# A change to a kernel

A Trainium2 kernel in raw Bass for eight cores. Each change is traced through the code before it is run; then its result is given, and at the end why.

## The inputs

From the reference program:

~~~python
kernel_name = 'mk_prb_d1_jaxref_1024_7a6278'
def setup_inputs(seed: int = 0):
    np.random.seed(seed)
    _w = jnp.asarray
    def _L0_attn_setup():
        import jax, jax.numpy as jnp
        import numpy as np
        LN_EPS = 1e-05
        key = jax.random.key(seed)
        ks = jax.random.split(key, 6)
        B, L, H, N = (4, 4096, 1024, 64)
        x = jax.random.normal(ks[0], (B, L, H), dtype=jnp.float32)
        gamma = jnp.ones((H,), dtype=jnp.float32)
        beta = jnp.zeros((H,), dtype=jnp.float32)
        LR = jax.random.normal(ks[1], (N,), dtype=jnp.float32)
        LI = jax.random.normal(ks[2], (N,), dtype=jnp.float32)
        CR = jax.random.normal(ks[3], (H, N), dtype=jnp.float32)
        CI = jax.random.normal(ks[4], (H, N), dtype=jnp.float32)
        D = jax.random.normal(ks[5], (H,), dtype=jnp.float32)
        return {'x': x, 'gamma': gamma, 'beta': beta, 'LR': LR, 'LI': LI, 'CR': CR, 'CI': CI, 'D': D}
    _L0_attn_in = _L0_attn_setup()
    def _L0_ffn_setup():
        import jax, jax.numpy as jnp
        import numpy as np
        B, S, H = (4, 2048, 1024)
        F = 4096
        E = 8
        JITTER_EPS = 0.01
        def _sparse_mixer_top2(scores, jitter_eps):
            vals, idx = jax.lax.top_k(scores, 2)
            neg_inf = -jnp.inf
            m1 = vals[:, :1]
            factor1 = jnp.maximum(jnp.abs(scores), m1)
            mask1 = (m1 - scores) / factor1 > 2 * jitter_eps
            p1 = jax.nn.softmax(jnp.where(mask1, neg_inf, scores), axis=-1)
            mult1 = jnp.take_along_axis(p1, idx[:, :1], axis=-1)[:, 0]
            m2 = vals[:, 1:2]
            factor2 = jnp.maximum(jnp.abs(scores), m2)
            mask2 = (m2 - scores) / factor2 > 2 * jitter_eps
            top1_onehot = jnp.arange(scores.shape[-1])[None, :] == idx[:, :1]
            s2 = jnp.where(top1_onehot, neg_inf, scores)
            p2 = jax.nn.softmax(jnp.where(mask2, neg_inf, s2), axis=-1)
            mult2 = jnp.take_along_axis(p2, idx[:, 1:2], axis=-1)[:, 0]
            return (mult1, mult2, idx)
        key = jax.random.key(seed)
        k0, k1, k2, k3, k4 = jax.random.split(key, 5)
        hidden_states = jax.random.normal(k0, (B, S, H), dtype=jnp.float32)
        gate_w = jax.random.normal(k1, (E, H), dtype=jnp.float32) * 0.02
        w1 = jax.random.normal(k2, (E, F, H), dtype=jnp.float32) * 0.02
        w2 = jax.random.normal(k3, (E, H, F), dtype=jnp.float32) * 0.02
        w3 = jax.random.normal(k4, (E, F, H), dtype=jnp.float32) * 0.02
        return {'hidden_states': hidden_states, 'gate_w': gate_w, 'w1': w1, 'w2': w2, 'w3': w3}
    _L0_ffn_in = _L0_ffn_setup()
    _d = {
        "L0_attn_x": _L0_attn_in["x"],
        "L0_attn_gamma": _L0_attn_in["gamma"],
        "L0_attn_beta": _L0_attn_in["beta"],
        "L0_attn_LR": _L0_attn_in["LR"],
        "L0_attn_LI": _L0_attn_in["LI"],
        "L0_attn_CR": _L0_attn_in["CR"],
        "L0_attn_CI": _L0_attn_in["CI"],
        "L0_attn_D": _L0_attn_in["D"],
        "L0_ffn_gate_w": _L0_ffn_in["gate_w"],
        "L0_ffn_w1": _L0_ffn_in["w1"],
        "L0_ffn_w2": _L0_ffn_in["w2"],
        "L0_ffn_w3": _L0_ffn_in["w3"],
    }
    _x0 = _d["L0_attn_x"]
    _d["L0_attn_x"] = jax.random.normal(jax.random.fold_in(jax.random.key(seed), 1), (1, 16384, 1024), dtype=_x0.dtype)
    del _x0
    return _d
~~~

## The kernel

This version passes the check below. Parts that the changes do not touch are left out, as marked.

~~~python
import math
import numpy as np
import concourse.bass as bass
import concourse.mybir as mybir
from concourse.bass_utils import run_bass_kernel_spmd
F32 = mybir.dt.float32
BF16 = mybir.dt.bfloat16
I32 = mybir.dt.int32
AF = mybir.ActivationFunctionType
OP = mybir.AluOpType
H = 1024
L = 16384
NCORE = 8
LC = L // NCORE
T = 128
NOWN = LC // T
NPRE = (L - LC) // T
GRP = 16
NGRP = NPRE // GRP
NPAIR = NPRE // 2
CAP = 576
# ... lines 22 to 24 left out
TILE_ROWS = (128, 128, 128, 128, 64)
NTT = len(TILE_ROWS)
FULL = 4 * T
# ... lines 28 to 34 stand in the diff
FAR_SLOT = 32
NST = 64
E = 8
F = 4096
NF = F // 128
NBLK = 24
NSLOT = 40
EPS = 1e-5
JIT2 = 0.02
TWO_PI = float(np.float32(2.0 * math.pi))
TWO_PI_ERR = float(np.float64(TWO_PI) - 2.0 * math.pi)
# ... lines 46 to 59 stand in the diff
    places = []
    for s in range(E * NSLOT):
# ... lines 62 to 90 left out
    slot = last + 1
    y_slot = []
    for i in range(2 * NOWN + 1):
        pe.setdefault(slot, []).append(("half", i))
        if i > 0:
            e = slot if slot % NSLOT >= NF else slot + 1
            act.setdefault(e, []).append(("y", i - 1))
            y_slot.append(e)
# ... lines 99 to 105 stand in the diff
            last = put("u", (j + 1, h), 0)
        slot = last if last % NSLOT >= NF else last + 1
    pool = {}
    for j in range(NOWN):
# ... lines 110 to 113 left out
        else:
            i = r // 2 + 9
            i = 13 if i < 13 else i
            where, ready = (q, i), q * NSLOT + 2 * (i - 9) + 2
            if i >= NBLK:
# ... lines 119 to 125 stand in the diff
    d_x = nc.dram_tensor("x_shift", [L, H], F32, kind="ExternalInput").ap()
    d_mask = nc.dram_tensor("mask_pre", [128, NPRE], F32, kind="ExternalInput").ap()
    d_xt = nc.dram_tensor("x_ownT", [NXT, 128, 4096], F32, kind="ExternalInput").ap()
    d_gw = nc.dram_tensor("gate_w", [128, 64], F32, kind="ExternalInput").ap()
    d_w13 = nc.dram_tensor("w13", [E, 16, 128, 4096], F32, kind="ExternalInput").ap()
    d_w2 = nc.dram_tensor("w2", [E, 8, 128, 4096], F32, kind="ExternalInput").ap()
    d_c = nc.dram_tensor("C_rows", [128, 1024], F32, kind="ExternalInput").ap()
# ... lines 133 to 136 left out
    d_out = nc.dram_tensor("out", [LC + CAP, H], F32, kind="ExternalOutput").ap()
    d_xn = nc.dram_tensor("xn_rows", [LC + CAP, H], BF16, kind="Internal").ap()
    d_list = nc.dram_tensor("expert_lists", [E * LSTR + CAP, 2], F32, kind="Internal").ap()
    DVE_STEPS, PE_STEPS, ACT_STEPS, POOL_STEPS = plan()
    A = nc.alloc_sbuf_tensor
    RINGF = A("RINGF", [128, 8 * 2048], F32)
    HTF = A("HTF", [128, 16 * CAP], F32)
    XT = A("XT", [128, 8 * CAP], BF16)
    ROWB = A("ROWB", [128, NTT * H], BF16)
    YBB = A("YBB", [128, NTT * H], F32)
# ... lines 147 to 149 left out
    ENTRY = A("ENTRY", [128, NOWN * 4], F32)
    SLOTI = A("SLOTI", [128, 2 * NOWN], I32)
    PASSI = A("PASSI", [128, 64], I32)
# ... lines 153 to 159 stand in the diff
    OWNS = A("OWNS", [128, 64], F32)
    PST = A("PST", [128, 64], F32)
# ... lines 162 to 164 left out
    WRK = A("WRK", [128, 4608], F32)
# ... lines 166 to 168 left out
    RING = [RINGF[:, i * 2048:(i + 1) * 2048].bitcast(BF16) for i in range(8)]
    HT = HTF[:, :].bitcast(BF16)
    ROWS = [ROWB[:, i * H:(i + 1) * H] for i in range(NTT)]
    YB = [YBB[:, i * H:(i + 1) * H] for i in range(NTT)]
    TT = XPX[:, :].bitcast(BF16)[:, 0:3 * H]
    CC = XPX[:, :].bitcast(BF16)[:, 3 * H:5 * H]
# ... lines 175 to 181 stand in the diff
    SB = [SSB[:, i * 512:(i + 1) * 512] for i in range(3)]
    R1, NB1, R2 = (OWNS[:, i * 16:(i + 1) * 16] for i in range(3))
    WB = WRK[:, :].bitcast(BF16)
    XP = [GB, BB, WRK[:, 0:H], WRK[:, H:2 * H]]
# ... lines 186 to 193 stand in the diff
    RP = GBB[:, :]
    KF = GBB[:, 0:H]
    PTMP = WRK[:, 0:H]
    C1F = WRK[:, H:2 * H]
    CSTG = SSB[:, 0:H]
# ... lines 199 to 201 left out
    FAF, FBF, FP, LK, ONESF = (WRK[:, 3904 + i * 128:4032 + i * 128] for i in range(5))
    GATEF = WRK[:, 4544:4608]
    ONEHOT, BEFORE, ONES = (ROUTEB[:, i * 128:(i + 1) * 128] for i in range(3))
    RSC = [RSCB[:, i * 128:(i + 1) * 128] for i in range(10)]
    SCORES, ORDER, KEEP2, NEAR2 = (SSB[:, 1024 + i * 128:1152 + i * 128] for i in range(4))
    GATEC, GSUM, ANG = X0[:, 0:64], X0[:, 64:72], X0[:, 72:200]
# ... lines 208 to 210 left out
    CONSTI, CONSTF = X0[:, 504:532].bitcast(I32), X0[:, 532:560]
# ... lines 212 to 215 left out
    CHUNKW = X0[:, 856:976].bitcast(BF16)
    PICK = X0[:, 1024:2048].bitcast(BF16)
    PS = [nc.alloc_psum_tensor(f"PSF{i}", [128, 512], F32) for i in range(8)]
    LA, LB, LQR, LQS, SGN, WCOL, NPI, PAR = (LAM[:, i:i + 1] for i in range(8))
    TMP = [LAM[:, 8 + i:9 + i] for i in range(11)]
    def pow_a(k):
        return LAM[:, 20 + k:21 + k]
# ... lines 223 to 269 left out
        scale = o3(R1).broadcast_to([128, NOWN, E])
# ... lines 271 to 365 left out
        for step in (1, 2, 4):
# ... lines 367 to 429 left out
    def own_scales(v, lo, hi):
# ... lines 431 to 440 left out
        v.tensor_mul(OT[:, 0:n], OV[:, 0:n], OY[:, 0:n])
# ... lines 442 to 455 stand in the diff
            v.tensor_mul(TMP[1], pow_s(k), pow_s(k))
            v.scalar_tensor_tensor(pow_s(k + 1), pow_a(k), 2.0, pow_s(k), OP.mult, OP.mult)
# ... lines 458 to 460 left out
    def unit_column(v, col, top):
        v.memset(col[0:64], top)
        v.memset(col[64:128], 1.0 - top)
# ... lines 464 to 484 left out
    cur = [0, 1, 2]
    def advance(v, h, k, add):
        src, dst = SB[cur[h]], SB[cur[2]]
# ... lines 488 to 491 left out
        cur[h], cur[2] = cur[2], cur[h]
        return v.drain()
    SEM_NAMES = (
# ... lines 495 to 499 left out
        "lags", "taps_mm", "taps", "wave_tr", "resp_mm", "resp_ev",
# ... lines 501 to 507 stand in the diff
        "adds_settled", "adds_done") + tuple("tail_%d" % q for q in range(E + NX)) \
        + ("extra_list",) + tuple("own_x_%d" % j for j in range(NOWN // 2)) \
# ... lines 510 to 512 left out
    sm = {n: nc.alloc_semaphore(n) for n in SEM_NAMES}
    def unit(q, f, c):
        return (q * NF + f) * 2 + c
# ... lines 516 to 518 left out
        return q * 16 + 2 * n + pair + 1
# ... lines 520 to 531 stand in the diff
        return sm["list_in" if q < E else "extra_list"]
    def lists_in(q):
        return 16 * E if q < E else 16 * (q - E + 1)
# ... lines 535 to 540 left out
    def entry(eng, reg, col):
        eng.reg_load(reg, PASSI[0:1, col:col + 1])
        return reg
    def in_order(eng, reg, body, i=0):
# ... lines 545 to 548 left out
    def load_list(eng, q, row):
        rows = d_list[row:row + NTT * T, :] if isinstance(row, int) else d_list[bass.ds(row, NTT * T), :]
        eng.dma_start(out=LISTB[:, q * 2 * NTT:(q + 1) * 2 * NTT].rearrange("p (t w) -> p t w", w=2),
                      in_=rows.rearrange("(t p) w -> p t w", p=128)).then_inc(list_sem(q), 16)
# ... lines 553 to 581 stand in the diff
        def prefix_loads(kind, first, count):
            for c in range(count):
                if c >= NXP:
                    sp.wait_ge(sm[kind + "_x"], c - NXP + 1)
                sp.dma_start(out=XP[c % NXP], in_=d_x[(first + c) * T:(first + c + 1) * T, :]).then_inc(
                    sm["%s_in_%d" % (kind, c % NXP)], 16)
            sp.wait_ge(sm[kind + "_x"], count)
        sp.wait_ge(sm["far"], 1)
# ... lines 590 to 592 left out
        sp.dma_start(out=GB, in_=d_gamma.unsqueeze(0).partition_broadcast(128)).then_inc(sm["gb_in"], 16)
        sp.dma_start(out=BB, in_=d_beta.unsqueeze(0).partition_broadcast(128)).then_inc(sm["gb_in"], 16)
        for j in range(NOWN):
            if j >= 2:
                sp.wait_ge(sm["u_rdy"], 2 * (j - 1))
            sp.dma_start(out=NR[j % 2], in_=d_xn[j * T:(j + 1) * T, :]).then_inc(sm["nr_%d" % (j % 2)], 16)
        sp.wait_ge(sm["extra_tab"], 1)
        def extra(sp, i):
            load_list(sp, E + i, sp.value_load(PASSI[0:1, 48 + i:49 + i]))
# ... lines 602 to 609 stand in the diff
        sp.wait_ge(sm["adds_settled"], E)
    def gpsimd_prog(g):
        g.dma_start(out=DROW, in_=d_D.unsqueeze(0)).then_inc(sm["d_in"], 16)
        g.dma_start(out=MASKB[:], in_=d_mask).then_inc(sm["mask_in"], 16)
# ... lines 614 to 620 stand in the diff
        g.affine_select(IDF[:], IDF[:], [[-1, 128]], OP.is_equal, 0.0, base=0,
                        channel_multiplier=1).then_inc(sm["ident_done"], 1)
        g.affine_select(IDB[:], IDB[:], [[-1, 128]], OP.is_equal, 0.0, base=0,
                        channel_multiplier=1).then_inc(sm["ident_done"], 1)
        g.affine_select(BEFORE, BEFORE, [[1, 128]], OP.is_gt, 0.0, base=0,
                        channel_multiplier=-1).then_inc(sm["order_mat"], 1)
        ids = ENTRY[:, :].bitcast(I32).rearrange("p (j k w) -> p j k w", k=2, w=2)
        for k in range(2):
            g.iota(ids[:, :, k, 0:1], [[T, NOWN], [1, 1]], base=0, channel_multiplier=1).then_inc(sm["token_ids"], 1)
        g.iota(XROW[:, 0:32], [[256, 16], [1, 2]], base=0, channel_multiplier=2)
        g.iota(XROW[:, 32:48], [[256, 8], [1, 2]], base=0, channel_multiplier=2).then_inc(sm["token_ids"], 1)
# ... lines 632 to 636 left out
        def load_block(q, i, e):
            b = q * NBLK + i
            was, wi = (b - 8) // NBLK, (b - 8) % NBLK
            if b >= 8 and wi < 16:
                g.wait_ge(sm["gu_mm"], unit(was, 2 * wi + 1, 1) + 1)
            elif b >= 8:
                g.wait_ge(sm["dn_mm"], down_pair(was, wi - 16, 1))
            if b < 8:
                g.wait_ge(sm["sc_mm"], b // 2 + 1)
            if e is not None:
                src = d_w13[e, i] if i < 16 else d_w2[e, i - 16]
                g.dma_start(out=RING[b % 8], in_=src).then_inc(ring_sem(b), 16)
                return
            table = (d_w13 if i < 16 else d_w2).rearrange("e i p (h c) -> (e i p h) c", h=2)
            for h in range(2):
                c = (q - E) * 2 * NBLK + 2 * i + h
                g.indirect_dma_start(
                    out=RING[b % 8][:, h * 2048:(h + 1) * 2048], out_offset=None, in_=table,
                    in_offset=bass.IndirectOffsetOnAxis(ap=XROW[:, c:c + 1], axis=0)).then_inc(ring_sem(b), 16)
        def gather_rows(q):
            if q == 0:
                g.wait_ge(sm["ids0"], 1)
# ... lines 659 to 664 stand in the diff
                if q > 0:
                    at = LISTB[0:n, (q * NTT + t) * 2:(q * NTT + t) * 2 + 1].bitcast(I32)
# ... lines 667 to 682 left out
        def settle_adds(q):
# ... lines 684 to 686 left out
            g.sem_inc(sm["adds_settled"], 1)
        own_added = [0]
        def add_ready(q, i):
            for j in POOL_STEPS.get((q, i), ()):
                g.wait_ge(sm["y_ev"], 2 * (j + 1))
                g.dma_start(out=d_out[j * T:(j + 1) * T, :], in_=YT[j % 2],
                            accum_op=OP.add).then_inc(sm["y_add_%d" % (j % 2)], 16)
                own_added[0] += 1
        def settle_own():
            for b in range(2):
# ... lines 697 to 709 stand in the diff
        started = 8
        for n in range(2 * NOWN):
# ... lines 712 to 719 left out
        g.wait_ge(sm["scattered"], 16 * 2 * NOWN)
# ... lines 721 to 723 left out
        for q in range(E):
            for i in range(NBLK):
                add_ready(q, i)
                if q > 0 or i >= started:
# ... lines 728 to 735 stand in the diff
                    gather_rows(q + 1)
# ... lines 737 to 750 left out
        in_order(g, nx, extra)
# ... lines 752 to 758 stand in the diff
        s.wait_ge(sm["lam_in"], 16)
# ... lines 760 to 764 left out
        s.activation(FA, FAF, AF.Identity)
        s.activation(FB, FBF, AF.Identity)
# ... lines 767 to 774 stand in the diff
        def normal(j):
            s.wait_ge(sm["own_st"], sum(1 for lo, hi in STATS if lo <= j))
            b = j % OWN_ROWS
            if j >= OWN_ROWS:
                s.wait_ge(sm["xn_st_%d" % b], 16 * (j // OWN_ROWS))
            s.activation(OWNROW[b], XOWN[j], AF.Identity, bias=NB1[:, j:j + 1],
# ... lines 781 to 786 stand in the diff
        s.wait_ge(sm["pass_tab"], 1)
        nx = s.alloc_register("extra_passes")
        far = s.alloc_register("far_groups")
        def norm(kind, n):
# ... lines 791 to 794 left out
            s.activation(NB[k], XP[n % NXP], AF.Identity, bias=PST[:, 44 + k:45 + k],
                         scale=PST[:, 40 + k:41 + k]).then_inc(sm[kind + "_x"], 1)
        def far_groups():
            for n in range(NFAR):
                norm("far", n)
# ... lines 800 to 818 left out
        def between(slot):
            for step, n in ACT_STEPS.get(slot, ()):
# ... lines 821 to 824 left out
                if step == "y":
# ... lines 826 to 828 left out
                        s.wait_ge(sm["y_add_%d" % (j % 2)], 16 * (j // 2))
# ... lines 830 to 836 stand in the diff
            n = TILE_ROWS[k]
            w = (q * NTT + k) * 2 + 1
            return s.activation(YB[k][0:n, qq * 256:(qq + 1) * 256], down_out(qq, k), AF.Identity,
                                scale=LISTB[0:n, w:w + 1])
        def experts(s, q):
            for f in range(NF):
                for c in range(2):
                    u = unit(q, f, c)
                    s.wait_ge(sm["gu_mm"], u + 1)
# ... lines 846 to 849 left out
                                 AF.Silu).then_inc(sm["silu"], 1)
# ... lines 851 to 865 stand in the diff
                            weigh(q, qq, k).then_inc(sm["dn_ev"], 1)
# ... lines 867 to 873 left out
    def tensor_prog(t):
# ... lines 875 to 920 left out
        far = t.alloc_register("far_groups")
# ... lines 922 to 933 left out
        def inverse(i, flipped):
            t.wait_ge(sm["prod"], i + 1)
# ... lines 936 to 947 stand in the diff
            u = UB[j % 2][:, h * 512:(h + 1) * 512]
            t.wait_ge(sm["u_rdy"], 2 * j + h + 1)
            if 0 < i < 2 * NOWN - 1:
                t.wait_ge(sm["st_ev"], min(i, 2 * NOWN - 2))
            t.matmul(PS[4][:, :], FA, u, start=True, stop=True, skip_group_check=True)
            mm = t.matmul(PS[5][:, :], FB, u, start=True, stop=True, skip_group_check=True)
            if j + 1 < NOWN:
                mm = t.matmul(PS[6][:, :], A1T, u, start=True, stop=True, skip_group_check=True)
            mm.then_inc(sm["fwd_mm"], 1)
        def prefix_pair(kind, p):
            for c in (2 * p, 2 * p + 1):
# ... lines 959 to 963 left out
                for h in range(2):
# ... lines 965 to 972 stand in the diff
                t.wait_ge(sm["c_in"], 16)
# ... lines 974 to 984 left out
            if step == "gm":
# ... lines 986 to 988 left out
                for i in range(GRP):
                    mm = t.matmul(PS[6][:, 256:256 + NGRP], ATAB[:, i * 128:(i + 1) * 128], masks[:, i, :],
                                  start=(i == 0), stop=(i == GRP - 1), skip_group_check=True)
                mm.then_inc(sm["gm_mm"], 1)
            if step == "taps":
                t.wait_ge(sm["lags"], 1)
                t.wait_ge(sm["cs_ev"], 2)
                t.matmul(PS[4 + n][:, :], LK, C1F[:, n * 512:(n + 1) * 512], start=True,
                         stop=True).then_inc(sm["taps_mm"], 1)
# ... lines 998 to 1006 stand in the diff
                    table_step(step, n)
                if step == "pair":
                    prefix_pair("pre", n)
                if step == "half":
                    if n > 0:
                        inverse(n - 1, flipped)
# ... lines 1013 to 1020 stand in the diff
        def gate_up_unit(q, f, c, n):
            b = q * NBLK + f // 2
            u = unit(q, f, c)
            o = CHUNK[c][0]
            for m in range(2):
                for hc in range(8):
                    w = ((f % 2) * 16 + m * 8 + hc) * 128
                    mm = t.matmul(PS[unit_bank(u) + m][:, 0:n], RING[b % 8][:, w:w + 128],
# ... lines 1029 to 1031 left out
        def gate_up(q):
            for f in range(NF):
# ... lines 1034 to 1036 left out
                for c in range(2):
# ... lines 1038 to 1055 left out
                    with t.Else():
                        with t.If_cmp(rows, MIDWIDTH, comp_op="IS_LE"):
                            gate_up_unit(q, f, c, MIDWIDTH - CHUNK[c][0]).then_inc(sm["gu_mm"], 1)
                        with t.Else():
                            gate_up_unit(q, f, c, CHUNK[c][1]).then_inc(sm["gu_mm"], 1)
                if q < E:
                    between(q * NSLOT + f, NTT * (q + 1))
        def project(q, n, k):
            b = q * NBLK + 16 + n
            rows_k = TILE_ROWS[k]
            for i in range(16):
                f = (n % 2) * 16 + i
                opens = f == 0 and k % 2 == 0
                mm = t.matmul(down_out(n // 2, k), HT[:, f * CAP + k * T:f * CAP + k * T + rows_k],
# ... lines 1070 to 1080 stand in the diff
                b = q * NBLK + 16 + n
                qq = n // 2
                t.wait_ge(ring_sem(b), ring_full(b))
                if n == 0:
                    t.wait_ge(sm["gmul"], unit(q, NF - 1, 0) + 1)
                if n == 1:
                    t.wait_ge(sm["gmul"], unit(q, NF - 1, 1) + 1)
                if n % 2 == 0 and qq >= 2:
                    t.wait_ge(sm["dn_ev"], 16 * q + 4 * (qq - 1))
                if q < E:
                    with t.If_ne(wide, 0):
                        short_tile(q, n)
                    if n % 2 == 1:
                        with t.Else():
                            t.sem_inc(sm["tail_mm"], 1)
                else:
                    short_tile(q, n)
                for pair in range(2):
                    if n == 0 and pair == 1:
                        t.wait_ge(sm["gmul"], unit(q, NF - 1, 1) + 1)
                    if n % 2 == 0 and qq >= 1 and pair == 0:
                        t.wait_ge(sm["tail_ev"], 4 * q + qq)
                    if n % 2 == 0 and qq >= 1 and pair == 1:
                        t.wait_ge(sm["dn_ev"], 16 * q + 4 * (qq - 1) + 2)
                    project(q, n, 2 * pair)
                    project(q, n, 2 * pair + 1).then_inc(sm["dn_mm"], 1)
                if q + 1 < E and n in FLIPS:
                    done = inverses[q * NSLOT + NF + n]
                    if done > 0:
                        t.wait_ge(sm["y_ev"], done)
                    flip_rows(t, q + 1, FLIPS.index(n))
# ... lines 1112 to 1132 left out
    def vector_prog(v):
# ... lines 1134 to 1210 left out
        def own_stats(lo, hi):
            for j in range(lo, hi):
                v.wait_ge(sm["own_x_%d" % (j // 2)], 32)
                v.bn_stats(BSO[:, j * 12:j * 12 + 6], XOWN[j][:, 0:512])
                v.bn_stats(BSO[:, j * 12 + 6:j * 12 + 12], XOWN[j][:, 512:1024])
            v.drain()
            for j in range(lo, hi):
                v.bn_aggr(MVO[:, 2 * j:2 * j + 2], BSO[:, j * 12:j * 12 + 12])
            v.drain()
            own_scales(v, lo, hi).then_inc(sm["own_st"], 1)
# ... lines 1221 to 1237 left out
        v.drain().then_inc(sm["flag"], 1)
        own_stats(*STATS[1])
# ... lines 1240 to 1252 stand in the diff
        first_places(v, RSC[8]).then_inc(sm["places"], 1)
        for half in range(2):
# ... lines 1255 to 1260 left out
        v.drain().then_inc(sm["far"], 1)
        near_tops(v).then_inc(sm["nears"], 1)
        far = v.alloc_register("far_groups")
# ... lines 1264 to 1307 left out
        def far_groups():
            for p in range(NFAR // 2):
                for k in range(4):
                    pair_step("far", "stat%d" % k, p)
                if p % 8 == 7:
# ... lines 1313 to 1339 stand in the diff
                if n == 0:
                    v.tensor_copy(FP[0:64, 0:1], LA[0:64])
                    v.tensor_copy(FP[64:128, 0:1], LB[64:128])
                    v.drain()
                for k in range(n, min(n + 2, 7)):
                    double(v, FP, 0, 1 << k, 1 << k, k)
            if step == "lags":
# ... lines 1347 to 1356 stand in the diff
                v.tensor_copy(PST[:, 48:48 + NGRP], PS[6][:, 256:256 + NGRP]).then_inc(sm["gm_ev"], 1)
# ... lines 1358 to 1364 left out
            if step == "kfd":
                v.wait_ge(sm["d_in"], 16)
                v.tensor_add(KF[0:1], KF[0:1], DROW)
# ... lines 1368 to 1374 stand in the diff
                if step == "group":
                    group_step("pre", 0, n, NGRP - 1)
                if step == "affine":
                    if n == 0:
                        v.wait_ge(sm["gb_in"], 32)
                    hs = slice(n * 512, (n + 1) * 512)
                    src, dst = SB[cur[n]], SB[cur[2]]
# ... lines 1382 to 1386 left out
                if step == "u":
                    j, h = n
                    hs = slice(h * 512, (h + 1) * 512)
# ... lines 1390 to 1392 left out
                    v.scalar_tensor_tensor(tmp, NR[j % 2][:, hs], R2[:, j:j + 1], GB[:, hs], OP.mult, OP.mult)
# ... lines 1394 to 1424 stand in the diff
                    o, n = CHUNK[c]
                    v.tensor_mul(HT[:, f * CAP + o:f * CAP + o + n],
                                 SILT[:, (u % 2) * 320:(u % 2) * 320 + n],
# ... lines 1428 to 1434 stand in the diff
                    take_rows(q + 1, FLIPS.index(k))
# ... lines 1436 to 1512 left out
~~~

## The check

Each version is built for the chip and then run in the instruction-level simulator with its race detector on. The run must end, and the outputs must be finite and agree with the reference within bounds. A version can fail by a data race, a semaphore race, a deadlock, NaN or inf, wrong values, a read of memory that it has not written, or a refusal by the build. The simulator fills memory that was never written with NaN and refuses most reads of bytes that still belong to an earlier tile.

## Change 1, to the kernel above

~~~diff
--- before.py
+++ after.py
@@ -28,7 +28,7 @@
 NX = 7
 NXT = 4
 OWN_ROWS = 9
-STATS = ((0, 8), (8, 14), (14, 16))
+STATS = ((0, 8), (8, 12), (12, 16))
 FLIPS = (1, 2, 3, 4, 5)
 NXP = 4
 NFAR = NPRE - GRP
@@ -46,14 +46,16 @@
 HALF_PI = 0.5 * math.pi
 PI_C = float(np.float32(math.pi))
 MAGIC = float(0x5F3759DF)
-DVE_TABLES = {2: ("c1f", 0), 3: ("c1f", 1), 4: ("cc", 0), 5: ("rp", 0), 6: ("rp", 2), 7: ("rp", 4), 8: ("rp", 6),
-              9: ("rp", 8), 10: ("rp", 9), 11: ("rp", 10), 12: ("fp", 0), 13: ("fp", 2), 14: ("fp", 4), 15: ("fp", 6),
-              16: ("lags", 0), 18: ("gm", 0), 21: ("kf", 0), 22: ("kfd", 0)}
-PE_TABLES = {1: ("cs", 0), 13: ("rpt", 0), 14: ("rpt", 1), 17: ("gm", 0), 18: ("taps", 0), 19: ("taps", 1),
-             24: ("resp", 0), 25: ("resp", 1), 26: ("resp", 2), 27: ("resp", 3)}
-ACT_TABLES = {15: ("pow", 0), 16: ("pow", 2), 26: ("resp", 0), 28: ("resp", 1)}
+DVE_TABLES = {2: ("c1f_a", 0), 3: ("c1f_b", 0), 4: ("c1f_a", 1), 5: ("c1f_b", 1), 6: ("cc_1", 0), 7: ("cc_2", 0),
+              8: ("rp_0", 0), 9: ("rp", 0), 10: ("rp", 2), 11: ("rp", 4), 12: ("rp_one", 6), 13: ("rp_one", 7),
+              14: ("rp_one", 8), 15: ("rp_lo", 9), 16: ("rp_hi", 9), 17: ("rp_lo", 10), 18: ("rp_hi", 10),
+              19: ("fp", 0), 20: ("fp", 2), 21: ("fp", 4), 22: ("fp", 6), 23: ("lags", 0), 25: ("gm", 0),
+              28: ("kf", 0), 29: ("kfd", 0)}
+PE_TABLES = {1: ("cs", 0), 19: ("rpt", 0), 20: ("rpt", 1), 24: ("gm", 0), 25: ("taps", 0), 26: ("taps", 1),
+             29: ("resp", 0), 30: ("resp", 1)}
+ACT_TABLES = {21: ("pow", 0), 22: ("pow", 2), 30: ("resp", 0), 31: ("resp", 1)}
 def room(slot):
-    if slot <= FAR_SLOT:
+    if slot < FAR_SLOT + 5:
         return 0
     return 1 if slot % NSLOT < NF else 2
 def plan():
@@ -99,7 +101,7 @@
         if i == 2 * NOWN:
             break
         j, h = i // 2, i % 2
-        for name in ("prod_a", "prod_b", "prod_s"):
+        for name in ("prod_a", "prod_b", "prod_c", "prod_s", "prod_t"):
             last = put(name, i, slot + 1)
         if j + 1 < NOWN:
             put("state", i, 0)
@@ -119,7 +121,7 @@
                 where, ready = (q + 1, i - NBLK), e
         pool.setdefault(where, []).append(j)
         assert j + 2 >= NOWN or ready + 2 <= y_slot[2 * (j + 2)], (j, ready, y_slot[2 * (j + 2)])
-    assert slot < E * NSLOT
+    assert slot < E * NSLOT and min(pool) >= (1, 7)
     return steps, pe, act, pool
 def build_program():
     nc = bass.Bass("TRN2", target_bir_lowering=False)
@@ -153,7 +155,7 @@
     XROW = A("XROW", [128, NX * 48], I32)
     LISTB = A("LISTB", [128, (E + NX) * NTT * 2], F32)
     ATAB = A("ATAB", [128, GRP * 128], BF16)
-    FT = A("FT", [128, 8 * 128], BF16)
+    FT = A("FT", [128, 6 * 128], BF16)
     XPX = A("XPX", [128, 3584], F32)
     GBB = A("GBB", [128, 2 * H], F32)
     SSB = A("SSB", [128, 3 * 512], F32)
@@ -175,7 +177,7 @@
     XOWN = [HTF[:, i * H:(i + 1) * H] for i in range(9)] + YB + [XPX[:, 2560:3584], WRK[:, 2048:3072]]
     XTG = [RINGF[:, g * 4096:(g + 1) * 4096] for g in range(NXT)]
     X0 = XT[:, :].bitcast(F32)
-    A1T, FA, FB, IA, IAN, IB, GP, GQ = (FT[:, i * 128:(i + 1) * 128] for i in range(8))
+    A1T, FA, FB, IA, IB, GS = (FT[:, i * 128:(i + 1) * 128] for i in range(6))
     T1, T2, T4 = (TT[:, i * H:(i + 1) * H] for i in range(3))
     C1, C2 = CC[:, 0:H], CC[:, H:2 * H]
     GB, BB = GBB[:, 0:H], GBB[:, H:2 * H]
@@ -186,8 +188,8 @@
     NB = [WB[:, 4096 + i * H:4096 + (i + 1) * H] for i in range(4)]
     NR = [WB[:, i * H:(i + 1) * H] for i in range(2)]
     UB = [WB[:, 2048 + i * H:2048 + (i + 1) * H] for i in range(2)]
-    PR = [WB[:, 4096 + i * 512:4096 + (i + 1) * 512] for i in range(4)]
-    PQ = [WB[:, 6144 + i * 512:6144 + (i + 1) * 512] for i in range(2)]
+    EVEN, ODD, STATE = (WB[:, 4096 + i * 512:4096 + (i + 1) * 512] for i in range(3))
+    PT = [WRK[:, 2816:3328], XPX[:, 2560:3072], XPX[:, 3072:3584]]
     YT = [ATAB[:, :].bitcast(F32), WRK[:, 3584:4608]]
     OWNROW = ROWS + [GBB[:, :].bitcast(BF16)[:, i * H:(i + 1) * H] for i in range(OWN_ROWS - NTT)]
     SCT = XPX[:, 1024:1536]
@@ -442,14 +444,17 @@
         v.drain()
         v.tensor_mul(R2[:, js], OT[:, 0:n], OY[:, 8:8 + n])
         return v.drain()
-    def double(v, tab, lo, hi, m, k):
-        src, dst = tab[:, lo:lo + m], tab[:, hi:hi + m]
-        t = PTMP[:, 0:m]
+    def double_cross(v, tab, lo, m, k):
+        src, t = tab[:, lo:lo + m], PTMP[:, 0:m]
         v.tensor_scalar(t[0:64], src[64:128], pow_s(k)[0:64], None, OP.mult)
         v.tensor_scalar(t[64:128], src[0:64], pow_s(k)[64:128], None, OP.mult)
         v.drain()
-        v.scalar_tensor_tensor(dst, src, pow_a(k), t, OP.mult, OP.add)
-        v.drain()
+    def double_sum(v, tab, lo, hi, m, k):
+        v.scalar_tensor_tensor(tab[:, hi:hi + m], tab[:, lo:lo + m], pow_a(k), PTMP[:, 0:m], OP.mult, OP.add)
+        v.drain()
+    def double(v, tab, lo, hi, m, k):
+        double_cross(v, tab, lo, m, k)
+        double_sum(v, tab, lo, hi, m, k)
     def square_powers(v):
         for k in range(11):
             v.tensor_mul(TMP[0], pow_a(k), pow_a(k))
@@ -501,7 +506,7 @@
         "flag", "flag_mm", "far", "pre_st", "pre_x", "pre_mm", "pre_grp",
         "far_st", "far_x", "far_mm", "far_grp", "gb_in",
         "nr_0", "nr_1", "u_rdy", "fwd_mm", "prod", "st_ev", "inv_mm", "y_ev", "y_add_0", "y_add_1",
-        "base_0", "base_1", "base_2", "base_3", "list_in", "row_0", "row_1", "row_2", "row_3", "row_4",
+        "base", "list_in", "row_0", "row_1", "row_2", "row_3", "row_4",
         "xt_tr", "xt_ev",
         "ring_0", "ring_1", "ring_2", "ring_3", "ring_4", "ring_5", "ring_6", "ring_7",
         "gu_mm", "silu", "gmul", "dn_mm", "dn_ev", "tail_mm", "tail_ev", "added",
@@ -520,12 +525,10 @@
     def down_bank(qq, j):
         return (3 * qq + j) % 4
     def down_out(qq, k):
-        n = TILE_ROWS[k]
-        bank = PS[down_bank(qq, 0 if k == 4 else 1 + k // 2)]
-        return bank[0:n, (k % 2) * 256:(k % 2) * 256 + 256]
-    BASE = ((14, 15, 0, 1, 2), (3, 4, 5), (6, 7, 8), (9, 10, 11, 12, 13))
-    def base_stored(eng, part):
-        eng.wait_ge(sm["base_%d" % part], 16 * len(BASE[part]))
+        bank = PS[down_bank(qq, 1 + k // 2)]
+        return bank[:, (k % 2) * 256:(k % 2) * 256 + 256]
+    def short_out(qq, odd):
+        return PS[down_bank(qq, 0)][64 * odd:64 * odd + 64, 0:256]
     def flip_bank(q, k):
         return PS[2 if q == 0 and k % 2 == 1 else 7][:, :].bitcast(BF16)
     def list_sem(q):
@@ -553,29 +556,30 @@
     def sync_prog(sp):
         sp.dma_start(out=GATEF, in_=d_gw).then_inc(sm["gate_in"], 16)
         def load_own(j):
-            sp.dma_start(out=XOWN[j], in_=d_x[(NPRE + j) * T:(NPRE + j + 1) * T, :]).then_inc(sm["own_x_%d" % (j // 2)], 16)
-        for j in range(8):
+            sp.dma_start(out=XOWN[j], in_=d_x[(NPRE + j) * T:(NPRE + j + 1) * T, :]).then_inc(
+                sm["own_x_%d" % (j // 2)], 16)
+        for j in range(12):
             load_own(j)
         for g in range(NXT):
             sp.dma_start(out=XTG[g], in_=d_xt[g]).then_inc(sm["xt_in_%d" % g], 16)
         sp.wait_ge(sm["empty_ids"], 1)
         sp.wait_ge(sm["empty_w"], 1)
         sp.dma_start(out=d_list.rearrange("(c s) w -> c (s w)", s=CAP), in_=EMPTY).then_inc(sm["empty_stored"], 16)
-        for j in range(8, NOWN):
+        for j in range(12, NOWN):
             load_own(j)
+        for j in range(NOWN):
+            b = j % OWN_ROWS
+            sp.wait_ge(sm["own_n"], j + 1)
+            sp.dma_start(out=d_xn[j * T:(j + 1) * T, :], in_=OWNROW[b]).then_inc(sm["xn_st_%d" % b], 16)
         sp.wait_ge(sm["pad_zero"], 1)
         for t in range(NTT):
             n = TILE_ROWS[t]
             sp.dma_start(out=d_xn[LC + t * T:LC + t * T + n, :],
                          in_=CC[0:n, 0:H]).then_inc(sm["pad_stored"], 16)
         for j in range(NOWN):
-            b = j % OWN_ROWS
-            sp.wait_ge(sm["own_n"], j + 1)
-            sp.dma_start(out=d_xn[j * T:(j + 1) * T, :], in_=OWNROW[b]).then_inc(sm["xn_st_%d" % b], 16)
-        for part in range(4):
-            for j in BASE[part]:
-                sp.wait_ge(sm["own_x_%d" % (j // 2)], 32)
-                sp.dma_start(out=d_out[j * T:(j + 1) * T, :], in_=XOWN[j]).then_inc(sm["base_%d" % part], 16)
+            sp.wait_ge(sm["gu_mm"], unit(0, 3 * j // 2 + 1, 1) + 1)
+            sp.dma_start(out=d_out[j * T:(j + 1) * T, :],
+                         in_=d_x[(NPRE + j) * T:(NPRE + j + 1) * T, :]).then_inc(sm["base"], 16)
         sp.wait_ge(sm["resp_mm"], 4)
         nx = sp.alloc_register("extra_passes")
         far = sp.alloc_register("far_groups")
@@ -602,8 +606,7 @@
             sp.wait_ge(list_sem(E + i), lists_in(E + i))
         in_order(sp, nx, extra)
         sp.wait_ge(sm["adds_done"], 1)
-        for part in range(4):
-            base_stored(sp, part)
+        sp.wait_ge(sm["base"], 16 * NOWN)
         for b in range(2):
             sp.wait_ge(sm["y_add_%d" % b], 16 * NOWN // 2)
         sp.wait_ge(sm["added"], 64 * E)
@@ -614,7 +617,7 @@
         g.iota(ANG[:, :].bitcast(I32), [[1, 128]], base=0, channel_multiplier=0)
         g.iota(CONSTI[:, 0:6], [[T, 6]], base=1, channel_multiplier=0)
         g.iota(CONSTI[:, 6:22], [[1, NOWN]], base=0, channel_multiplier=0)
-        g.iota(CONSTI[:, 22:27], [[T, 5]], base=LC, channel_multiplier=1)
+        g.iota(CONSTI[:, 22:27], [[T, 5]], base=0, channel_multiplier=1)
         g.iota(CONSTI[:, 27:28], [[1, 1]], base=0, channel_multiplier=1)
         g.iota(KI32[:, 0:1], [[1, 1]], base=0, channel_multiplier=1).then_inc(sm["index_done"], 1)
         g.wait_ge(sm["ident_ones"], 1)
@@ -659,6 +662,8 @@
             else:
                 g.wait_ge(list_sem(q), lists_in(q))
                 g.wait_ge(sm["xt_tr"], NTT * q)
+            if q == 1:
+                g.wait_ge(sm["pad_stored"], 16 * NTT)
             for t in range(NTT):
                 n = TILE_ROWS[t]
                 at = IDS0[0:n, t:t + 1]
@@ -697,13 +702,11 @@
                 if own_added[0] > b:
                     g.wait_ge(sm["y_add_%d" % b], 16 * ((own_added[0] - b + 1) // 2))
         g.wait_ge(sm["own_x_%d" % (NOWN // 2 - 1)], 32)
-        for i in range(3):
-            load_block(0, i, 0)
+        load_block(0, 0, 0)
         for b in range(OWN_ROWS):
             g.wait_ge(sm["xn_st_%d" % b], 16 * len(range(b, NOWN, OWN_ROWS)))
-        g.wait_ge(sm["pad_stored"], 16 * NTT)
         gather_rows(0)
-        for i in range(3, 8):
+        for i in range(1, 8):
             load_block(0, i, 0)
         g.wait_ge(sm["empty_stored"], 16)
         g.wait_ge(sm["entries"], 1)
@@ -728,8 +731,7 @@
                     load_block(q, i, q)
                 if i == 7 and q > 0:
                     if q == 1:
-                        for part in range(4):
-                            base_stored(g, part)
+                        g.wait_ge(sm["base"], 16 * NOWN)
                     settle_own()
                     add_rows(q - 1)
                 if i == (started if q == 0 else 7) and q + 1 < E:
@@ -752,7 +754,6 @@
         g.drain().then_inc(sm["adds_done"], 1)
     def scalar_prog(s):
         s.dma_start(out=LAM[:, 8:10], in_=d_lam).then_inc(sm["lam_in"], 16)
-        s.dma_start(out=CSTG, in_=d_c).then_inc(sm["c_in"], 16)
         s.wait_ge(sm["angles"], 1)
         s.activation(FAF, FP, AF.Sin, bias=NPI, scale=TWO_PI / 256.0)
         s.activation(FBF, LK, AF.Sin, bias=NPI, scale=TWO_PI / 256.0).then_inc(sm["waves"], 1)
@@ -767,8 +768,6 @@
         s.activation(IA, FAF, AF.Identity, scale=WCOL)
         s.wait_ge(sm["wave_tr"], 1)
         s.activation(IB, PS[6][:, 128:256], AF.Identity, scale=WCOL)
-        s.drain()
-        s.activation(IAN, IA, AF.Identity, scale=-1.0)
         s.wait_ge(sm["lam_ang"], 1)
         s.activation(TMP[0], TMP[5], AF.Sin)
         s.activation(TMP[1], TMP[6], AF.Sin).then_inc(sm["lam_sin"], 1)
@@ -781,6 +780,7 @@
                          scale=R1[:, j:j + 1]).then_inc(sm["own_n"], 1)
         for j in range(NOWN):
             normal(j)
+        s.dma_start(out=CSTG, in_=d_c).then_inc(sm["c_in"], 16)
         s.wait_ge(sm["nears"], 1)
         s.activation(RSC[2], RSC[2], AF.Exp)
         s.activation(NEAR2, NEAR2, AF.Exp).then_inc(sm["near_exp"], 1)
@@ -830,7 +830,6 @@
                     s.activation(YT[j % 2][:, h * 512:(h + 1) * 512], PS[7][:, :],
                                  AF.Identity).then_inc(sm["y_ev"], 1)
             if slot == FAR_SLOT:
-                base_stored(s, 0)
                 with s.If_ne(entry(s, far, 60), 0):
                     far_groups()
         def weigh(q, qq, k):
@@ -851,15 +850,11 @@
                 if q < E:
                     between(q * NSLOT + f)
             s.wait_ge(list_sem(q), lists_in(q))
-            if q == 0:
-                base_stored(s, 3)
-            else:
+            if q > 0:
                 s.wait_ge(sm["adds_settled"], q)
             for n in range(8):
                 qq = n // 2
                 if n % 2 == 1:
-                    s.wait_ge(sm["tail_mm"], 4 * q + qq + 1)
-                    weigh(q, qq, 4).then_inc(sm["tail_ev"], 1)
                     for pair in range(2):
                         s.wait_ge(sm["dn_mm"], down_pair(q, n, pair))
                         for k in (2 * pair, 2 * pair + 1):
@@ -936,12 +931,9 @@
             if i > 0:
                 t.wait_ge(sm["y_ev"], i)
             t.wait_ge(sm["xt_ev"], flipped)
-            t.matmul(PS[7][:, :], GP, PQ[0], start=True, stop=False, skip_group_check=True)
-            t.matmul(PS[7][:, :], GQ, PQ[1], start=False, stop=False, skip_group_check=True)
-            t.matmul(PS[7][:, :], IA, PR[0], start=False, stop=False, skip_group_check=True)
-            t.matmul(PS[7][:, :], IAN, PR[1], start=False, stop=False, skip_group_check=True)
-            t.matmul(PS[7][:, :], IB, PR[2], start=False, stop=False, skip_group_check=True)
-            t.matmul(PS[7][:, :], IB, PR[3], start=False, stop=True,
+            t.matmul(PS[7][:, :], GS, STATE, start=True, stop=False, skip_group_check=True)
+            t.matmul(PS[7][:, :], IA, EVEN, start=False, stop=False, skip_group_check=True)
+            t.matmul(PS[7][:, :], IB, ODD, start=False, stop=True,
                      skip_group_check=True).then_inc(sm["inv_mm"], 1)
         def forward(i):
             j, h = i // 2, i % 2
@@ -965,8 +957,8 @@
                     mm = t.matmul(PS[4 + h][:, :], a, NB[c % 4][:, h * 512:(h + 1) * 512], start=(i == 0),
                                   stop=(i == GRP - 1), skip_group_check=True)
             mm.then_inc(sm[kind + "_mm"], 1)
-        def far_groups():
-            for p in range(NFAR // 2):
+        def far_group(g):
+            for p in range(8 * g, 8 * g + 8):
                 prefix_pair("far", p)
         def table_step(step, n):
             if step == "cs":
@@ -998,9 +990,9 @@
             if step == "resp":
                 t.wait_ge(sm["taps"], 1)
                 t.wait_ge(sm["gm_ev"], 1)
-                h = n // 2
-                t.matmul(PS[4 + n][:, :], FAF if n % 2 == 0 else FBF, KF[:, h * 512:(h + 1) * 512], start=True,
-                         stop=True).then_inc(sm["resp_mm"], 1)
+                for k in range(2):
+                    t.matmul(PS[4 + 2 * n + k][:, :], FAF if k == 0 else FBF, KF[:, n * 512:(n + 1) * 512], start=True,
+                             stop=True).then_inc(sm["resp_mm"], 1)
         def between(slot, flipped):
             for step, n in PE_STEPS.get(slot, ()):
                 if step in ("cs", "rpt", "gm", "taps", "resp"):
@@ -1013,8 +1005,10 @@
                     if n < 2 * NOWN:
                         forward(n)
             if slot == FAR_SLOT:
-                with t.If_ne(entry(t, far, 60), 0):
-                    far_groups()
+                entry(t, far, 60)
+                for g in range(NGRP - 1):
+                    with t.If_ne(far, 0):
+                        far_group(g)
         inverses = []
         for slot in range(E * NSLOT):
             inverses.append(sum(1 for k in range(slot) for step, n in PE_STEPS.get(k, ()) if step == "half" and n > 0))
@@ -1070,11 +1064,19 @@
                               RING[b % 8][:, i * 256:(i + 1) * 256],
                               start=opens, stop=(f == NF - 1), skip_group_check=True)
             return mm
+        def project_short(q, n):
+            b = q * NBLK + 16 + n
+            for i in range(16):
+                f = (n % 2) * 16 + i
+                mm = t.matmul(short_out(n // 2, f % 2), HT[:, f * CAP + FULL:f * CAP + CAP],
+                              RING[b % 8][:, i * 256:(i + 1) * 256],
+                              start=(f < 2), stop=(f >= NF - 2), skip_group_check=True)
+            return mm
         def short_tile(q, n):
             if n % 2 == 0:
-                project(q, n, 4)
+                project_short(q, n)
             else:
-                project(q, n, 4).then_inc(sm["tail_mm"], 1)
+                project_short(q, n).then_inc(sm["tail_mm"], 1)
         def down_projection(q):
             flipped = NTT * (q + 1)
             for n in range(8):
@@ -1240,13 +1242,13 @@
         v.wait_ge(sm["sc_mm"], NXT)
         v.tensor_copy(SCT, PS[5][:, :])
         v.drain().then_inc(sm["sc_flat"], 1)
+        own_stats(*STATS[2])
         v.wait_ge(sm["empty_stored"], 16)
         v.wait_ge(sm["sc_tr"], 1)
         v.tensor_copy(SCORES.rearrange("p (g t e) -> p g t e", g=NXT, e=E),
                       PS[4][:, :].rearrange("p (t g w) -> p g t w", t=4, g=NXT)[:, :, :, 0:E])
         v.drain()
         top_two(v).then_inc(sm["tops"], 1)
-        own_stats(*STATS[2])
         v.wait_ge(sm["rank_mm"], 1)
         v.tensor_copy(RSC[8], PS[7][:, 128:256])
         v.drain()
@@ -1313,27 +1315,35 @@
                     for h in range(2):
                         group_step("far", p // 8, h, p // 8)
         def table_step(step, n):
-            if step == "c1f":
-                hs = slice(n * 512, (n + 1) * 512)
+            hs = slice(n * 512, (n + 1) * 512)
+            if step == "c1f_a":
                 v.wait_ge(sm["cs_tr"], 1)
                 v.tensor_scalar(PTMP[0:64, hs], PS[4 + n][64:128, :], LQS[0:64], None, OP.mult)
                 v.tensor_scalar(PTMP[64:128, hs], PS[4 + n][0:64, :], LQS[64:128], None, OP.mult)
                 v.drain()
+            if step == "c1f_b":
                 v.scalar_tensor_tensor(C1F[:, hs], PS[4 + n][:, :], LQR, PTMP[:, hs], OP.mult, OP.add)
                 v.drain().then_inc(sm["cs_ev"], 1)
-            if step == "cc":
+            if step == "cc_1":
                 v.wait_ge(sm["pad_stored"], 16 * NTT)
                 v.tensor_copy(C1, C1F)
+            if step == "cc_2":
                 v.tensor_copy(C2[0:64], C1F[64:128])
                 v.tensor_copy(C2[64:128], C1F[0:64])
-            if step == "rp":
-                if n == 0:
-                    unit_column(v, RP[:, 2047:2048], 1.0)
-                    v.memset(SSB[:, 0:1024], 0.0)
-                    v.drain()
-                for k in range(n, n + 2 if n < 8 else n + 1):
+            if step == "rp_0":
+                unit_column(v, RP[:, 2047:2048], 1.0)
+                v.memset(SSB[:, 0:1024], 0.0)
+                v.drain()
+            if step in ("rp", "rp_one"):
+                for k in range(n, n + 2 if step == "rp" else n + 1):
                     m = 1 << k
                     double(v, RP, 2048 - m, 2048 - 2 * m, m, k)
+            if step == "rp_lo":
+                m = 1 << n
+                double_cross(v, RP, 2048 - m, m, n)
+            if step == "rp_hi":
+                m = 1 << n
+                double_sum(v, RP, 2048 - m, 2048 - 2 * m, m, n)
                 if n == 10:
                     v.drain().then_inc(sm["powers"], 1)
             if step == "fp":
@@ -1347,10 +1357,8 @@
                 v.memset(LK[0:64, 0:1], 1.0)
                 v.memset(LK[64:128, 0:1], 0.0)
                 v.tensor_scalar(LK[:, 1:128], FP[:, 0:127], SGN, None, OP.mult)
-                v.tensor_copy(GP[0:64], FP[0:64])
-                v.tensor_scalar(GP[64:128], FP[0:64], -1.0, None, OP.mult)
-                v.tensor_scalar(GQ[0:64], FP[64:128], -1.0, None, OP.mult)
-                v.tensor_scalar(GQ[64:128], FP[64:128], -1.0, None, OP.mult)
+                v.tensor_copy(GS[0:64], FP[0:64])
+                v.tensor_scalar(GS[64:128], FP[64:128], -1.0, None, OP.mult)
                 v.drain().then_inc(sm["lags"], 1)
             if step == "gm":
                 v.wait_ge(sm["gm_mm"], 1)
@@ -1368,7 +1376,7 @@
                 v.drain().then_inc(sm["taps"], 1)
         def between(slot):
             for step, n in DVE_STEPS.get(slot, ()):
-                if step in ("c1f", "cc", "rp", "fp", "lags", "gm", "kf", "kfd"):
+                if slot < FAR_SLOT:
                     table_step(step, n)
                 if step in ("stat0", "stat1", "stat2", "stat3"):
                     pair_step("pre", step, n)
@@ -1394,31 +1402,45 @@
                     v.drain()
                     v.tensor_add(UB[j % 2][:, hs], tmp, BB[:, hs]).then_inc(sm["u_rdy"], 1)
                     v.drain()
-                if step in ("prod_a", "prod_b", "prod_s"):
+                if step in ("prod_a", "prod_b", "prod_c", "prod_s", "prod_t"):
                     h = n % 2
                     hs = slice(h * 512, (h + 1) * 512)
                     if n == 0 and step == "prod_a":
                         v.wait_ge(sm["resp_ev"], 2)
                     if step == "prod_a":
                         v.wait_ge(sm["fwd_mm"], n + 1)
-                        v.tensor_mul(PR[0], PS[4][:, :], T1[:, hs])
-                        v.tensor_mul(PR[1], PS[5][:, :], T2[:, hs])
+                        v.tensor_mul(PT[0], PS[4][:, :], T1[:, hs])
+                        v.tensor_mul(PT[1], PS[5][:, :], T2[:, hs])
                     elif step == "prod_b":
-                        v.tensor_mul(PR[2], PS[5][:, :], T4[:, hs])
-                        v.tensor_mul(PR[3], PS[4][:, :], T2[:, hs])
+                        v.tensor_sub(EVEN, PT[0], PT[1])
+                        v.tensor_mul(PT[2], PS[5][:, :], T4[:, hs])
+                    elif step == "prod_c":
+                        v.tensor_mul(PT[0], PS[4][:, :], T2[:, hs])
+                        v.drain()
+                        v.tensor_add(ODD, PT[2], PT[0])
+                    elif step == "prod_s":
+                        v.tensor_mul(PT[1], SB[cur[h]], C1[:, hs])
+                        v.tensor_mul(PT[2], SB[cur[h]], C2[:, hs])
                     else:
-                        v.tensor_mul(PQ[0], SB[cur[h]], C1[:, hs])
-                        v.tensor_mul(PQ[1], SB[cur[h]], C2[:, hs])
+                        v.tensor_sub(STATE[0:64], PT[1][0:64], PT[1][64:128])
+                        v.tensor_add(STATE[64:128], PT[2][64:128], PT[2][0:64])
                         v.drain().then_inc(sm["prod"], 1)
+                    v.drain()
                 if step == "state":
                     advance(v, n % 2, 7, PS[6][:, :]).then_inc(sm["st_ev"], 1)
             if slot == FAR_SLOT:
                 with v.If_ne(entry(v, far, 60), 0):
                     far_groups()
+        def fold_short(q, qq):
+            w = (q * NTT + 4) * 2 + 1
+            y = YB[4][0:64, qq * 256:(qq + 1) * 256]
+            scale = LISTB[0:64, w:w + 1]
+            v.wait_ge(sm["tail_mm"], 4 * q + qq + 1)
+            v.tensor_scalar(y, short_out(qq, 0), scale, None, OP.mult)
+            v.drain()
+            v.scalar_tensor_tensor(y, short_out(qq, 1), scale, y, OP.mult, OP.add).then_inc(sm["tail_ev"], 1)
         def experts(v, q):
             for f in range(NF):
-                if q == 0 and f in (0, 10, 21):
-                    base_stored(v, (0, 10, 21).index(f))
                 for c in range(2):
                     u = unit(q, f, c)
                     v.wait_ge(sm["silu"], u + 1)
@@ -1428,7 +1450,12 @@
                                  PS[unit_bank(u) + 1][:, 0:n]).then_inc(sm["gmul"], 1)
                 if q < E:
                     between(q * NSLOT + f)
+            v.wait_ge(list_sem(q), lists_in(q))
+            if q > 0:
+                v.wait_ge(sm["adds_settled"], q)
             for k in range(8):
+                if k % 2 == 1:
+                    fold_short(q, k // 2)
                 if q < E:
                     between(q * NSLOT + NF + k)
                 if q + 1 < E and k in FLIPS:
~~~

### Trace

1. Hunks in order.
 - STATS becomes (0,8),(8,12),(12,16).
 - The DVE, PE and ACT table slots move later; `room` opens at slot 37.
 - The plan gains "prod_c" and "prod_t", plus an assert on `min(pool)`.
 - FT shrinks to 6 columns blocks: IAN, GP, GQ go and GS comes.
 - PR/PQ become EVEN, ODD, STATE (bf16 in WRK) and PT[0..2] (fp32 in WRK and XPX).
 - `double` is split into `double_cross` and `double_sum`.
 - Semaphores base_0..3 become one "base".
 - `short_out` puts the short tile on two 64-partition halves of one bank.
 - SP is reordered: base rows are copied DRAM to DRAM from d_x, and the pad store comes after the xn stores.
 - The iota base for CONSTI 22:27 changes from LC to 0.
 - Pool waits for pad_stored at q == 1, loads one ring block first, and waits on "base".
 - ACT moves the CSTG load, drops IAN and drops the short tile.
 - PE: three inverse matmuls, resp in pairs, far groups in seven Ifs, `project_short`.
 - DVE: new table steps, products and `fold_short`.

2. Buffers for the products. WB is WRK as bf16. EVEN, ODD, STATE take WB 4096 to 5632, that is WRK 2048:2816. PT[0] is WRK 2816:3328, below YT[1] at 3584. PT[1] and PT[2] are XPX 2560:3584. TT is XPX 0:1536 and CC is 1536:2560. Nothing live overlaps; XOWN[14] and XOWN[15] there are finished with once the normals are done.

3. FT: A1T, FA, FB, IA, IB, GS are six blocks of 128 and FT is 6 * 128 wide. It fits.

4. Is the new inverse the same sum? The old one gave IA·PR0 − IA·PR1 + IB·(PR2 + PR3); EVEN = PT0 − PT1 and ODD = PT2 + PT0 match. The old state part, with GP = [F0; −F0] and GQ = [−F1; −F1], was F0·(top − bottom of S·C1) − F1·(top + bottom of S·C2). GS = [F0; −F1] with STATE[0:64] = top − bottom and STATE[64:128] = bottom + top gives the same. The algebra is right.

5. Are the operands of those new instructions legal? The lines are
 `v.tensor_sub(STATE[0:64], PT[1][0:64], PT[1][64:128])`
 `v.tensor_add(STATE[64:128], PT[2][64:128], PT[2][0:64])`.
 PT[1] is XPX[:, 2560:3072] and PT[2] is XPX[:, 3072:3584], both SBUF. In the first, in0 starts at partition 0 and in1 at partition 64; in the second, 64 and 0. Each is a `tensor_tensor` with two SBUF tensor inputs in different quadrants (0 and 2). The Trainium skill's VectorE page says that the compiler back end compares the start partitions of the SBUF inputs of `tensor_tensor` and refuses the instruction with NCC_IBIR297 when they differ. The output's position does not enter into it.

6. Does the older cross-half work share this shape? `v.tensor_scalar(t[0:64], src[64:128], pow_s(k)[0:64], None, OP.mult)` is a `tensor_scalar`, which is not among the checked instructions. The following `scalar_tensor_tensor` has src, pow_a and t all at partition 0. So these lines supply no instance of a checked instruction with unequal starts. The instructions in step 5 are new.

7. Are they really emitted? `for name in ("prod_a", "prod_b", "prod_c", "prod_s", "prod_t")` puts one of each for every i from 0 to 31, and the final `else` in `between` handles "prod_t". The first, a middle (i = 15) and the last (i = 31) all emit both lines: 64 offending instructions. No branch removes them.

8. `fold_short`: the first instruction reads PSUM partitions 0:64 and an SBUF scalar at 0. The second reads PSUM at 64:128, with scale and y in SBUF at 0. There is one PSUM tensor, and the SBUF starts are equal, so it is legal. The drain separates the write and read of y.

9. `project_short`: f = 0 starts quadrants 0 and 1, and f = 1 starts quadrants 2 and 3 of `down_bank(qq, 0)`. Each has_written zero region is per bank and quadrant, so neither clears the other. Stops are at f = 30 and 31. Banks for qq = 0..3 are 0, 3, 2, 1. Bank 2 at qq = 2 was last read by pair 1 of qq = 0, and dn_ev 16q + 4 covers it. Bank 1 at qq = 3 was pair 1 of qq = 1, and dn_ev 16q + 8 covers it. Pair 0 of qq takes the bank of the previous short tile, behind tail_ev 4q + qq. Whether `add_rows` and the next gate-up wait on tail_ev lies in left-out lines.

10. Base rows: j = 15 waits for unit(0, 23, 1) + 1, below f = 32, and needs nothing visible that SP issues later. Pool waits for 16 * NOWN = 256 before its first add; min(pool) is asserted at or above (1, 7). These agree.

11. Table order: powers are set at DVE slot 18 and rpt runs at PE 19; pow is at ACT 21 and 22 and gm at PE 24; lags at 23 precede taps at 25; kfd at 29 precedes resp at PE 29, where DVE needs only units already computed. No cycle.

12. PS[7] after resp: PE resp 1 writes PS[6] and PS[7], and ACT's ("resp", 1) is now at slot 31, after the last silu of q = 0. PE's flip at n = 1 uses `flip_bank(1, 0)`, which is PS[7]. Before it the printed waits are gmul of unit(0, 31, 1) and the ring, and gmul follows from a silu that ACT issues ahead of its slot 31 step. The first dn_ev wait is at n = 2. With far equal to 0 the printed lines do not order the flip behind ACT's read. A wait may stand in the left-out `flip_rows`, so this is a possible race, not a certain one.

13. Changed iota: base 0 gives expert 0's padding slots, apparently, real rows of xn, all stored before the gather. Its consumer is left out.

14. Weighing. The two cross-half instructions in "prod_t" break the rule on SBUF input starts on every schedule, and they are met when the kernel is built for the chip, before any simulation. The possible PS[7] race of step 12 and the unseen tail_ev waits would come later. The forecast is a refusal by the build on `tensor_sub` with inputs at partitions 0 and 64; should the build let it through, the race is the next candidate.

Verdict before the run: the build refuses it (chance of passing: 7 in 100).

### Result

The version failed with a data race.

~~~text
PsumBankConflict: PSUM bank conflict (core 0): PE WRITE(PSF7) and the earlier Activation READ(PSF7) both use PSUM bank 7, partitions 0-31, and nothing orders them: the earlier instruction is Activation instruction #109 and engine PE is only synchronized with Activation instructions through #105.
Prior Instruction I-2738 : ACT Activation out=[dt.bfloat16@XPX_set+2560:[[7168, 1], [1, 512]]] in=[dt.float32@PSF7_set:[[512, 1], [1, 512]], 0, 1, 0] func=ActivationFunctionType.Identity 
Current Instruction I-15660 :  PE Matmult out=[dt.bfloat16@PSF7_set:[[1024, 128], [1, 128]]] in=[dt.bfloat16@IDB_set:[[128, 128], [1, 128]], dt.bfloat16@ROWB_set:[[5120, 128], [1, 128]]] start_tensor_calc=True stop_tensor_calc=True is_transpose=True tile_size=(128, 128) tile_position=(0, 0) 
  F
~~~

## Trying a fix

Step 12 found this fault. The message's PE write to PSF7 is the q = 0 flip at n = 1; Activation #109 reads PSF7 for T4 (XPX_set+2560), likely within ("resp", 1), now at ACT slot 31. PE knows Activation only through #105. Waiting for the `resp_ev` count of 2 that DVE already awaits before using T4 orders them.

~~~diff
--- before.py
+++ after.py
@@ -1108,4 +1108,6 @@
                     project(q, n, 2 * pair + 1).then_inc(sm["dn_mm"], 1)
                 if q + 1 < E and n in FLIPS:
+                    if q == 0 and n == FLIPS[0]:
+                        t.wait_ge(sm["resp_ev"], 2)
                     done = inverses[q * NSLOT + NF + n]
                     if done > 0:
~~~

DVE already relies on `resp_ev` at 2 for T4, so that count should follow Activation #109. ACT needs only responses that PE issued by slot 30, so the new PE wait closes no visible cycle, and later flips follow it in queue order. The main risk is a second fault: `tail_ev` moved from ACT to DVE, and left-out waits on `dn_ev` may no longer cover the short tile for the row adds or the next gate-up. Chance of passing: 72 in 100.

The patched version passed the check.

The run confirms that waiting for two `resp_ev` counts orders PE's first flip behind ACT's read of PSF7, and that the feared `tail_ev` fault did not show; no chip ran it. The count's place on the ACT copies is a left-out line, so the try guessed there. The patch cures the fault. PE gives up starting its flips before those copies end. Moving `("resp", 0)` and `("resp", 1)` to ACT slots 29 and 30, ahead of the silus of f = 31, might also serve, untested.

## Why change 1 failed

The deciding rule, on the Trainium skill's PSUM page, is that two engines may not use one bank and quadrant at once, so the accesses need an order. Before the change ACT's copies stood in slot 28, ahead of the silus of f = 29 to 31, so PE's gmul wait covered them. On a chip an overlap raises PSUM_COLLISION, and an early transpose would corrupt T4. Two projection steps precede the flip, so the overlap may be rare.

The trace in hindsight. Step 12 found the fault, but step 14 ranked it below step 5, so the forecast was a build refusal.

Step 1 counts seven Ifs for the far groups; `for g in range(NGRP - 1)` makes six, since NGRP is 112 // 16 = 7.

Step 14 assumed that the check's build applies NCC_IBIR297 to `v.tensor_sub(STATE[0:64], PT[1][0:64], PT[1][64:128])`. The skill's VectorE page does say that the compiler back end refuses unequal SBUF starts, but this build let the version reach the simulator. The patched version keeps both prod_t lines and passed. Nothing printed shows whether that build runs the back-end check that the page describes, so step 14 claimed too much in saying that the build refusal comes first.

Step 10 was too quick with "These agree". `min(pool) >= (1, 7)` admits (1, 7), and there `add_ready(q, i)` stands ahead of `g.wait_ge(sm["base"], 16 * NOWN)` in the Pool loop, so the assert alone does not put every add behind the base rows. Neither run reports a fault there.

Step 12 could have been firmer. Comparing ACT_TABLES before and after shows that slot 28 had three later f values of silu to carry the order, and slot 31 has none.

To carry over. When a PSUM evacuation is moved to a later slot on its engine, check whether the wait that used to cover it follows an instruction issued after the evacuation; a wait met by an earlier one, here the last silu, no longer protects the bank from its next writer.
